# A change to a kernel

A Trainium2 kernel in Tile for eight cores. Each change is traced through the code before it is run; then its result is given, and at the end why.

## The inputs

From the reference program:

~~~python
kernel_name = 'mk_cond_resid_d2_seqx_r2_b13ec0'
~~~

The reference program's inputs, by name, type and shape, before any split over the cores:

~~~text
x: bfloat16 [8, 1024, 512]
cond_512: bfloat16 [8, 256]
L0_cond_weight: bfloat16 [512, 512]
L0_cond_bias: bfloat16 [512]
L0_cond_affine_w: bfloat16 [512, 256]
L0_cond_affine_b: bfloat16 [512]
L1_cond_k_aff_w: bfloat16 [512, 256]
L1_cond_k_aff_b: bfloat16 [512]
L1_cond_k_w: bfloat16 [512, 512]
L1_cond_k_b: bfloat16 [512]
L1_cond_o_aff_w: bfloat16 [512, 256]
L1_cond_o_aff_b: bfloat16 [512]
L1_cond_o_w: bfloat16 [512, 512]
L1_cond_o_b: bfloat16 [512]
~~~

## The kernel

This version passes the check below.

~~~python
import math
from contextlib import ExitStack
from concourse import mybir
from concourse.libnrt import PhysicalAddress, get_dma_mask_from_physical, logical_to_physical_core_id
from concourse.masks import make_identity
F32 = mybir.dt.float32
BF16 = mybir.dt.bfloat16
ACT = mybir.ActivationFunctionType
ALU = mybir.AluOpType
AX = mybir.AxisListType.X
P = 128
B, L, C, H, D = 8, 1024, 512, 16, 32
CT = C // P
CH = 256
NCH = L // CH
NS = 2
CS = CH // 4
NG = 16
ALL = ("core_a", "core_b", "hbm")
SCALE = 1.0 / math.sqrt(D)
BIG = 30000.0
def input_shard_spec():
    return {"x": (ALL, None, None), "cond_512": (ALL, None)}
def kernel(tc, ins, outs):
    nc = tc.nc
    out = outs[0]
    x, cond = ins["x"], ins["cond_512"]
    Ws = [ins["L0_cond_weight"], ins["L1_cond_k_w"], ins["L1_cond_o_w"]]
    As = [ins["L0_cond_affine_w"], ins["L1_cond_k_aff_w"], ins["L1_cond_o_aff_w"]]
    vecs = [ins["L0_cond_affine_b"], ins["L0_cond_bias"], ins["L1_cond_k_aff_b"], ins["L1_cond_k_b"],
            ins["L1_cond_o_aff_b"], ins["L1_cond_o_b"]]
    with ExitStack() as st:
        const = st.enter_context(tc.tile_pool(name="const", bufs=1))
        work = st.enter_context(tc.tile_pool(name="work", bufs=2))
        rcv = st.enter_context(tc.tile_pool(name="rcv", bufs=1))
        psT = st.enter_context(tc.psum_pool(name="psT", bufs=2))
        psX = st.enter_context(tc.psum_pool(name="psX", bufs=3))
        pieces = [(n, 0, P) for n in range(NCH - 1)] + [(NCH - 1, 0, 64), (NCH - 1, 64, P)]
        oall = [const.tile([P, 2, C], BF16, name=f"oall{n}") for n in range(NCH)]
        with tc.manual_schedule():
            body(tc, nc, const, work, psT, psX, oall, x, cond, Ws, As, vecs)
        ev = [rcv.tile([P, B, 2, C], BF16, name=f"ev{n}") for n in range(NCH)]
        pid = nc.sync.partition_id()
        with tc.collective(replica_groups=[list(range(8))], shared_outs=[e[:] for e in ev], sems=2 * len(pieces)) as cc:
            for arm in tc.SwitchCoreId([mybir.EngineType.Pool]):
                rank = arm.logical % 8
                first = arm.logical - rank
                phys = [logical_to_physical_core_id(first + r, arm.node_id_4, trn_type="TRN2") for r in range(8)]
                pa = PhysicalAddress.from_phys(phys[0])
                masks = [get_dma_mask_from_physical(ps, phys[0]) for ps in phys]
                total = [sum(bin(m).count("1") for m in masks[4 * f:4 * f + 4]) for f in range(2)]
                for i, (n, p0, p1) in enumerate(pieces):
                    cc.remote_dma(ev[n][p0:p1, rank], oall[n][p0:p1], remote_sem=cc.sems[2 * i + rank // 4], pid=pa.pnc,
                                  routing_id=pa.rid, dma_engine_mask=masks[rank])
                if rank == 0:
                    for i, (n, p0, p1) in enumerate(pieces):
                        for f in range(2):
                            cc.wait_inc(cc.sems[2 * i + f], total[f], acquire=[ev[n][p0:p1, 4 * f:4 * f + 4]])
            with tc.If(pid == 0):
                for n, p0, p1 in pieces:
                    dst = out[:, CH * n:CH * n + CH, :].rearrange("b (p e) o -> p b (e o)", e=2)
                    for hb in range(2):
                        bs = slice(4 * hb, 4 * hb + 4)
                        nc.sync.dma_start(out=dst[p0:p1, bs], in_=ev[n][p0:p1, bs].rearrange("p b e o -> p b (e o)"))
def body(tc, nc, const, work, psT, psX, oall, x, cond, Ws, As, vecs):
    def tile(shape, dt, name):
        return const.tile(shape, dt, name=name)
    aff = [const.tile([P, CT, 256], BF16, name="aff", bufs=3) for i in range(3)]
    Wn = [const.tile([P, CT, C], BF16, name="Wn", bufs=3) for i in range(3)]
    xs = tile([P, NCH, 2, C], BF16, "xs")
    wbc = tile([P, 256], BF16, "wbc")
    vrow = [tile([8, P], BF16, "vrow0"), tile([12, P], BF16, "vrow1")]
    obr = tile([1, C], BF16, "obr")
    ident = tile([P, P], BF16, "ident")
    ones = tile([P, C], BF16, "ones")
    def ldw(eng, i):
        eng.dma_start(out=Wn[i][:], in_=Ws[i].rearrange("(t p) s -> p t s", p=P))
    def lda(eng, i):
        eng.dma_start(out=aff[i][:], in_=As[i].rearrange("(t p) s -> p t s", p=P))
    def ldv(eng, i):
        r = 4 * (i if i < 2 else i - 2)
        eng.dma_start(out=vrow[i >= 2][r:r + 4, :], in_=vecs[i].rearrange("(t p) -> t p", p=P))
    def ldx(eng, n):
        eng.dma_start(out=xs[:, n], in_=x[0, CH * n:CH * n + CH, :].rearrange("(e p) c -> p e c", p=P))
    warmed = tile([P, CT], F32, "warmed")
    mhalf = tile([P, CT], F32, "mhalf")
    nc.gpsimd.memset(mhalf[:], -0.5)
    nc.vector.memset(ones[:], 1.0)
    make_identity(nc, ident[:])
    wv = Ws[0].rearrange("(t p) s -> p t s", p=P)
    lda(nc.scalar, 0)
    nc.scalar.dma_start(out=Wn[0][:, :, 0:256], in_=wv[:, :, 0:256])
    nc.scalar.activation(warmed[:], mhalf[:], ACT.Exp)
    nc.sync.dma_start(out=wbc[:], in_=cond[0:1, :].to_broadcast([P, 256]))
    ldv(nc.sync, 0)
    ldv(nc.sync, 1)
    nc.sync.dma_start(out=Wn[0][:, :, 256:512], in_=wv[:, :, 256:512])
    ldx(nc.sync, 0)
    lda(nc.sync, 1)
    ldw(nc.sync, 1)
    for i in range(2, 5):
        ldv(nc.sync, i)
    nc.sync.dma_start(out=obr[:], in_=vecs[5].rearrange("(a s) -> a s", a=1))
    ldx(nc.sync, 1)
    lda(nc.sync, 2)
    ldw(nc.sync, 2)
    ldx(nc.sync, 2)
    ldx(nc.sync, 3)
    i16 = tile([P, 16], BF16, "i16")
    blk = tile([P, 8], BF16, "blk")
    mP = tile([P, 4], F32, "mP")
    mB = tile([P, 4], F32, "mB")
    mL = tile([P, 4], F32, "mL")
    B16 = tile([P, P], BF16, "B16")
    E32 = tile([P, D], BF16, "E32")
    vcol = tile([P, 20], F32, "vcol")
    style = tile([P, 3, CT], F32, "style")
    s2 = tile([P, 3, CT], BF16, "s2")
    demod = tile([P, 3, CT], F32, "demod")
    WT = [tile([P, CT, C], BF16, f"WT{i}") for i in range(3)]
    WS = tile([P, CT, C], BF16, "WS")
    Zp = [tile([P, CS, 48], BF16, f"Zp{i}") for i in range(2)]
    x1T = [tile([P, CT, CH], BF16, f"x1T{n}") for n in range(NCH)]
    gains = [1.0 / 16.0, 1.0, 1.0]
    vofs = [0, 8, 16]
    def style_sums(i, t0=0, t1=CT):
        for t in range(t0, t1):
            junk = work.tile([P, 256], BF16, name="junk")
            nc.vector.tensor_tensor_reduce(
                out=junk[:], in0=aff[i][:, t, :], in1=wbc[:], op0=ALU.mult, op1=ALU.add,
                scale=gains[i], scalar=0.0, accum_out=style[:, i, t:t + 1])
    def style_end(i):
        nc.vector.tensor_add(style[:, i, :], style[:, i, :], vcol[:, vofs[i]:vofs[i] + CT])
    def transposes(i, pts):
        for ct in range(CT):
            for ot in range(CT):
                nc.tensor.transpose(pts[ct // 2][:, ct % 2, ot * P:(ot + 1) * P], Wn[i][:, ot, ct * P:(ct + 1) * P],
                                    ident[:])
    def tbanks():
        return [psX.tile([P, 2, C], BF16, name="pX") for _ in range(2)]
    def styled(i, pts):
        for ct, pt in ((0, pts[0]), (2, pts[1]), (1, pts[0]), (3, pts[1])):
            if ct < 2:
                nc.vector.tensor_scalar(out=WT[i][:, ct, :], in0=pt[:, ct % 2, :], scalar1=style[:, i, ct:ct + 1],
                                        scalar2=None, op0=ALU.mult)
            else:
                nc.scalar.activation(WT[i][:, ct, :], pt[:, ct % 2, :], ACT.Copy, scale=style[:, i, ct:ct + 1])
    def squares_s(i, on_act):
        sq = work.tile([P, CT, C], BF16, name="sq")
        nc.vector.tensor_mul(sq[:, 0:2, :], WT[i][:, 0:2, :], WT[i][:, 0:2, :])
        if on_act:
            nc.scalar.activation(sq[:, 2:4, :], WT[i][:, 2:4, :], ACT.Square)
        else:
            nc.vector.tensor_mul(sq[:, 2:4, :], WT[i][:, 2:4, :], WT[i][:, 2:4, :])
        return sq
    def demods(i, sq, rhs):
        pd = psT.tile([P, CT], F32, name="pT")
        for ot in range(CT):
            for ct in range(CT):
                nc.tensor.matmul(pd[:, ot:ot + 1], lhsT=sq[:, ct, ot * P:(ot + 1) * P], rhs=rhs(ct),
                                 start=ct == 0, stop=ct == CT - 1)
        tmp = work.tile([P, CT], F32, name="tmp")
        nc.vector.tensor_scalar(out=tmp[:], in0=pd[:], scalar1=1e-8, scalar2=None, op0=ALU.add)
        nc.gpsimd.tensor_tensor(out=demod[:, i, :], in0=tmp[:], in1=mhalf[:], op=ALU.pow)
    def scaled(i):
        dg = work.tile([P, CT, P], BF16, name="dg", bufs=1)
        for ot in range(CT):
            nc.vector.tensor_scalar(out=dg[:, ot, :], in0=ident[:], scalar1=demod[:, i, ot:ot + 1], scalar2=None,
                                    op0=ALU.mult)
        for ct in range(CT):
            pt = psT.tile([P, 512], F32, name="pT")
            for ot in range(CT):
                nc.tensor.matmul(pt[:, ot * P:(ot + 1) * P], lhsT=Wn[i][:, ot, ct * P:(ct + 1) * P],
                                 rhs=dg[:, ot, :], start=True, stop=True, skip_group_check=True)
            if ct % 2:
                nc.vector.tensor_scalar(out=WT[i][:, ct, :], in0=pt[:], scalar1=style[:, i, ct:ct + 1],
                                        scalar2=None, op0=ALU.mult)
            else:
                nc.scalar.activation(WT[i][:, ct, :], pt[:], ACT.Copy, scale=style[:, i, ct:ct + 1])
    def xpose(n, on_dve=0, xT=None):
        xT = xT or work.tile([P, CT, CH], BF16, name="xT", bufs=3)
        for e in range(2):
            pt = psT.tile([P, CT, P], BF16, name="pT")
            for ct in range(CT):
                nc.tensor.transpose(pt[:, ct, :], xs[:, n, e, ct * P:(ct + 1) * P], ident[:])
            if e < on_dve:
                nc.vector.tensor_copy(out=xT[:, :, e * P:(e + 1) * P], in_=pt[:])
            else:
                nc.scalar.copy(out=xT[:, :, e * P:(e + 1) * P], in_=pt[:])
        return xT
    def evac(out, ps, i, ot, on_dve):
        b = 4 + 8 * i
        if on_dve:
            nc.vector.tensor_scalar(out=out, in0=ps, scalar1=demod[:, i, ot:ot + 1], scalar2=vcol[:, b + ot:b + ot + 1],
                                    op0=ALU.mult, op1=ALU.add)
        else:
            nc.scalar.activation(out, ps, ACT.Identity, bias=vcol[:, b + ot:b + ot + 1], scale=demod[:, i, ot:ot + 1])
    def l0_mm(n, xT, o2, ps=None):
        ps = ps or psT.tile([P, 2, CH], F32, name="pT")
        for k in range(2):
            ot = 2 * o2 + k
            for ct in range(CT):
                nc.tensor.matmul(ps[:, k, :], lhsT=WT[0][:, ct, ot * P:(ot + 1) * P], rhs=xT[:, ct, :],
                                 start=ct == 0, stop=ct == CT - 1)
        return ps
    def l0_evac(ps, o2, dve=()):
        y = work.tile([P, 2, CH], BF16, name="y", bufs=3)
        for k in range(2):
            evac(y[:, k, :], ps[:, k, :], 0, 2 * o2 + k, k in dve)
        return y
    def l0_end(n, xT, o2, y):
        nc.vector.tensor_scalar(out=y[:], in0=y[:], scalar1=-256.0, scalar2=256.0, op0=ALU.max, op1=ALU.min)
        nc.vector.tensor_add(x1T[n][:, 2 * o2:2 * o2 + 2, :], y[:], xT[:, 2 * o2:2 * o2 + 2, :])
    kTs, Lt = {}, {}
    def kproj_mm(n, o2, ps=None):
        if o2 == 0:
            kTs[n] = work.tile([P, CT, CH], BF16, name="kT")
        ps = ps or psT.tile([P, 2, CH], F32, name="pT")
        for k in range(2):
            ot = 2 * o2 + k
            for ct in range(CT):
                nc.tensor.matmul(ps[:, k, :], lhsT=WT[1][:, ct, ot * P:(ot + 1) * P], rhs=x1T[n][:, ct, :],
                                 start=ct == 0, stop=ct == CT - 1)
        return ps
    def kproj_evac(n, o2, ps, on_dve=False):
        for k in range(2):
            ot = 2 * o2 + k
            evac(kTs[n][:, ot, :], ps[:, k, :], 1, ot, on_dve)
    def select(n, s):
        kv = kTs[n][:].rearrange("p i (s c w) -> p i s c w", s=2, c=4)
        ps = psT.tile([P, 4, CT, 32], F32, name="pT")
        for r in range(4):
            for c in range(4):
                nc.tensor.matmul(ps[32 * c:32 * c + 32, r], lhsT=ident[:, 32 * r:32 * r + 32],
                                 rhs=kv[:, :, s, c, :], start=True, stop=True, skip_group_check=True)
        nc.scalar.copy(out=Zp[n % 2][:, 32 * s:32 * s + 32, 0:16].rearrange("p t (i r) -> p r i t", r=4), in_=ps[:])
    def expand(n, s, pool=1):
        Lt[n, s] = work.tile([P, 32, 4, 16], BF16, name="L", bufs=3)
        for c in range(4):
            eng = nc.gpsimd if c < pool else nc.vector
            eng.tensor_scalar(out=Lt[n, s][:, :, c, :], in0=Zp[n % 2][:, 32 * s:32 * s + 32, 0:16],
                                    scalar1=mL[:, c:c + 1], scalar2=None, op0=ALU.mult)
    def scores(n, s):
        px = psX.tile([P, 2, 512], F32, name="pX")
        for g in range(NG):
            for e in range(2):
                t = 32 * s + 2 * g + e
                nc.tensor.matmul(px[64 * e:64 * e + 64, g // 8, 48 * (g % 8):48 * (g % 8) + 48],
                                 lhsT=Lt[n, s][:, 2 * g + e].rearrange("p c j -> p (c j)"), rhs=Zp[n % 2][:, t, :],
                                 start=g % 8 == 0, stop=False, skip_group_check=True)
        return px, px[:, :, 0:384].rearrange("p k (g w) -> p k g w", w=48)
    def maxes(n, s, px, sv):
        nm = work.tile([P, 2, 8], BF16, name="nm", bufs=3)
        nc.vector.tensor_reduce(out=nm[:], in_=sv[:, :, :, 0:16], axis=AX, op=ALU.max, negate=True)
        dm = work.tile([P, NG, 16], BF16, name="dm", bufs=3)
        nc.vector.tensor_tensor(out=dm[:], in0=i16[:].unsqueeze(1).to_broadcast([P, NG, 16]),
                                in1=nm[:].rearrange("p k g -> p (k g)").unsqueeze(2).to_broadcast([P, NG, 16]),
                                op=ALU.mult)
        Vn = V[(NS * n + s) % 3]
        nc.scalar.copy(out=Vn[:, :, 0:32].rearrange("p (k g) d -> p k g d", k=2), in_=sv[:, :, :, 16:48])
        return dm, Vn
    V = [tile([P, NG, 33], BF16, f"V{i}") for i in range(3)]
    def exps(px, sv, dm, Vn):
        for k in range(2):
            nc.tensor.matmul(sv[:, k, :, 0:16], lhsT=B16[:], rhs=dm[:, 8 * k:8 * k + 8, :], start=False, stop=True,
                             skip_group_check=True)
        pbd = work.tile([P, NG, 2, 4, 8], BF16, name="pbd", bufs=3)
        for c in range(4):
            nc.scalar.activation(pbd[:, :, :, c, :].rearrange("p (k g) e i -> p k g i e", k=2),
                                 sv[:, :, :, 0:16].rearrange("p k g (i e) -> p k g i e", e=2), ACT.Exp,
                                 bias=mB[:, c:c + 1], scale=SCALE)
        return px, pbd, Vn
    aTs = {}
    def attn(n, s, px, pbd, Vn):
        if s == 0:
            aTs[n] = work.tile([P, 8, P], BF16, name="aT")
        for g in range(NG):
            for e in range(2):
                es = slice(64 * e, 64 * e + 64)
                nc.tensor.matmul(px[es, g // 8, 33 * (g % 8):33 * (g % 8) + 33],
                                 lhsT=pbd[es, g].rearrange("p e c i -> p (e c i)"), rhs=Vn[es, g, :],
                                 start=True, stop=True, skip_group_check=True)
    def norm(n, s, px):
        av = px[:, :, 0:264].rearrange("p k (g d) -> p k g d", d=33)
        rd = work.tile([P, 2, 8], F32, name="rd")
        nc.vector.reciprocal(rd[:], av[:, :, :, 32])
        an = work.tile([P, 2, 8, D], BF16, name="an")
        nc.vector.tensor_tensor(out=an[:], in0=av[:, :, :, 0:32], in1=rd[:].unsqueeze(3).to_broadcast([P, 2, 8, D]),
                                op=ALU.mult)
        nc.vector.transpose(out=aTs[n][:].rearrange("p i (s c u) -> p s u c i", s=2, c=4)[:, s],
                            in_=an[:].rearrange("p k g d -> p (k g d)"))
    pos = {}
    def resid(n, p0=0, p1=P, po=None):
        if po is None:
            px = psX.tile([P, 2, C], F32, name="pX")
            po = [px[:, 0], px[:, 1]]
        pos[n] = po
        xv = x1T[n][:].rearrange("p f (w g) -> p f g w", g=2)
        for g in range(2):
            nc.tensor.matmul(po[g][p0:p1, :], lhsT=ones[0:1, p0:p1], rhs=obr[:], start=True, stop=False,
                             skip_group_check=True)
            for ft in range(CT):
                nc.tensor.matmul(po[g][p0:p1, ft * P:(ft + 1) * P], lhsT=xv[:, ft, g, p0:p1], rhs=ident[:],
                                 start=False, stop=False, skip_group_check=True)
    def oproj(n, i0, i1, p0=0, p1=P):
        po = pos[n]
        for i in range(i0, i1):
            for g in range(2):
                gs = slice(64 * g, 64 * g + 64)
                w = WT[2] if i % 2 == g else WS
                nc.tensor.matmul(po[g][p0:p1, :], lhsT=aTs[n][gs, i, p0:p1], rhs=w[gs, i // 2, :],
                                 start=False, stop=i == 7, skip_group_check=True)
    def oend(n, p0=0, p1=P):
        po = pos[n]
        nc.scalar.copy(out=oall[n][p0:p1, 0], in_=po[0][p0:p1, :])
        nc.vector.tensor_copy(out=oall[n][p0:p1, 1], in_=po[1][p0:p1, :])
    def one_bank(pool, nm):
        return pool.tile([P, 512], F32, name=nm)
    def half(ps):
        return ps[:].rearrange("p (k t) -> p k t", k=2)
    def spin(ps, k):
        for _ in range(k):
            nc.tensor.matmul(ps, lhsT=ones[:, 0:P], rhs=ones[:], start=True, stop=True, skip_group_check=True)
    with nc.allow_low_precision("sums of one 1 and zeros"):
        nc.vector.tensor_reduce(out=i16[:], in_=ident[:].rearrange("p (a q) -> p q a", q=16), axis=AX, op=ALU.add)
        nc.vector.tensor_reduce(out=blk[:], in_=ident[:].rearrange("p (a q) -> p a q", q=16), axis=AX, op=ALU.add)
        nc.vector.tensor_reduce(out=E32[:], in_=ident[:].rearrange("p (a q) -> p q a", q=D), axis=AX, op=ALU.add)
    nc.vector.tensor_reduce(out=mP[:], in_=blk[:].rearrange("p (a t) -> p t a", t=4), axis=AX, op=ALU.add)
    nc.vector.tensor_scalar(out=mB[:], in0=mP[:], scalar1=BIG, scalar2=-BIG, op0=ALU.mult, op1=ALU.add)
    nc.vector.tensor_reduce(out=mL[:], in_=blk[:].rearrange("p (a t) -> p a t", t=2), axis=AX, op=ALU.add)
    nc.vector.tensor_copy(out=B16[:].rearrange("p (a q) -> p a q", q=16), in_=blk[:].unsqueeze(2).to_broadcast([P, 8, 16]))
    for i in range(3):
        nc.gpsimd.memset(V[i][:, :, 32:33], 1.0)
    def zpack(n):
        nc.gpsimd.tensor_copy(out=Zp[n][:, :, 16:48], in_=E32[:].unsqueeze(1).to_broadcast([P, CS, D]))
    zpack(0)
    spin(one_bank(psT, "pT")[:], 9)
    pv = psT.tile([P, 8], BF16, name="pT")
    nc.tensor.transpose(pv[:], vrow[0][:], ident[0:8, 0:8])
    style_sums(0)
    nc.vector.tensor_copy(out=vcol[:, 0:8], in_=pv[:])
    style_end(0)
    pt = tbanks()
    transposes(0, pt)
    styled(0, pt)
    xT = {0: xpose(0)}
    pb = half(one_bank(psX, "pX"))
    spin(pb.rearrange("p k t -> p (k t)"), 6)
    sq0 = squares_s(0, False)
    style_sums(1, 0, 2)
    pa = l0_mm(0, xT[0], 0)
    demods(0, sq0, lambda ct: ones[:, 0:1])
    style_sums(1, 2, 4)
    pw = psT.tile([P, 12], BF16, name="pT")
    nc.tensor.transpose(pw[:], vrow[1][:], ident[0:12, 0:12])
    nc.vector.tensor_copy(out=vcol[:, 8:20], in_=pw[:])
    style_end(1)
    pt = tbanks()
    transposes(1, pt)
    ya = l0_evac(pa, 0)
    l0_mm(0, xT[0], 1, pb)
    xT[1] = work.tile([P, CT, CH], BF16, name="xT", bufs=3)
    styled(1, pt)
    yb = l0_evac(pb, 1, (0, 1))
    l0_end(0, xT[0], 0, ya)
    l0_end(0, xT[0], 1, yb)
    sq1 = squares_s(1, True)
    xpose(1, 0, xT[1])
    pa, pb = half(one_bank(psX, "pX")), half(one_bank(psX, "pX"))
    spin(pb.rearrange("p k t -> p (k t)"), 4)
    kproj_mm(0, 0, pa)
    demods(1, sq1, lambda ct: ones[:, 0:1])
    kproj_mm(0, 1, pb)
    zpack(1)
    kproj_evac(0, 0, pa)
    kproj_evac(0, 1, pb, True)
    pa, pb = half(one_bank(psX, "pX")), half(one_bank(psX, "pX"))
    l0_mm(1, xT[1], 0, pa)
    select(0, 0)
    expand(0, 0, 0)
    l0_mm(1, xT[1], 1, pb)
    ya = l0_evac(pa, 0)
    select(0, 1)
    yb = l0_evac(pb, 1, (0, 1))
    l0_end(1, xT[1], 0, ya)
    l0_end(1, xT[1], 1, yb)
    style_sums(2)
    style_end(2)
    nc.vector.tensor_mul(s2[:, 2, :], style[:, 2, :], style[:, 2, :])
    sq2 = work.tile([P, CT, C], BF16, name="sq")
    wt2 = tile([P, 2, C], BF16, "wt2")
    pt2 = []
    def sq2_part():
        for ct in range(2):
            nc.scalar.activation(sq2[:, ct, :], pt2[0][:, ct, :], ACT.Square)
        nc.vector.tensor_copy(out=wt2[:], in_=pt2[0][:, 2:4, :])
        nc.gpsimd.tensor_mul(sq2[:, 2:4, :], wt2[:], wt2[:])
    def period(h, prev):
        n, s = divmod(h, 2)
        nxt, nxt2 = n + 1 < NCH, n + 2 < NCH
        px, sv = scores(n, s)
        dm, Vn = maxes(n, s, px, sv)
        if prev:
            attn(*divmod(h - 1, 2), *prev)
        if s == 0:
            if nxt:
                kproj_evac(n + 1, 0, kproj_mm(n + 1, 0))
        elif nxt:
            select(n + 1, 0)
        nxtprev = exps(px, sv, dm, Vn)
        if prev:
            norm(*divmod(h - 1, 2), prev[0])
        if s == 0:
            expand(n, 1, n < 2)
            if nxt:
                kproj_evac(n + 1, 1, kproj_mm(n + 1, 1))
            if n == 0:
                xT[2] = xpose(2, 2)
                pt2.append(psX.tile([P, CT, C], BF16, name="pX"))
                transposes(2, [pt2[0][:, 0:2], pt2[0][:, 2:4]])
                sq2_part()
            elif n == 1:
                scaled(2)
                for g in range(2):
                    gs, gt = slice(64 * g, 64 * g + 64), slice(64 - 64 * g, 128 - 64 * g)
                    nc.sync.dma_start(out=WS[gs], in_=WT[2][gt])
            else:
                resid(n - 1)
                oproj(n - 1, 0, 8 if n == 3 else 4)
                if n == 3:
                    oend(n - 1)
            if n + 3 < NCH:
                xT[n + 3] = xpose(n + 3, 2)
        else:
            if nxt:
                expand(n + 1, 0, n < 1)
            if nxt2:
                ya = l0_evac(l0_mm(n + 2, xT[n + 2], 0), 0)
            if n == 0:
                demods(2, sq2, lambda ct: s2[:, 2, ct:ct + 1])
            elif n == 1:
                resid(0)
                oproj(0, 0, 4)
            elif n == 2:
                oproj(1, 4, 8)
                oend(1)
            if nxt2:
                yb = l0_evac(l0_mm(n + 2, xT[n + 2], 1), 1, (1,))
                l0_end(n + 2, xT[n + 2], 0, ya)
                l0_end(n + 2, xT[n + 2], 1, yb)
            if n == 1:
                oproj(0, 4, 8)
                oend(0)
            if nxt:
                select(n + 1, 1)
        return nxtprev
    prev = None
    for h in range(2 * NCH):
        prev = period(h, prev)
    n = NCH - 1
    resid(n, 0, 64, [one_bank(psT, "pT"), one_bank(psT, "pT")])
    oproj(n, 0, 8, 0, 64)
    attn(n, 1, *prev)
    norm(n, 1, prev[0])
    oend(n, 0, 64)
    resid(n, 64, P, [one_bank(psX, "pX"), one_bank(psX, "pX")])
    oproj(n, 0, 8, 64, P)
    oend(n, 64, P)
~~~

## The check

Each version is built for the chip and then run in the instruction-level simulator with its race detector on. The run must end, and the outputs must be finite and agree with the reference within bounds. A version can fail by a data race, a semaphore race, a deadlock, NaN or inf, wrong values, a read of memory that it has not written, or a refusal by the build. The simulator fills memory that was never written with NaN and refuses most reads of bytes that still belong to an earlier tile. Tile gives a tile its slot at its first write; tiles of one tag take their slots in the order in which the code first writes them, while other ready work may be reordered; a deadlock over slots is found when the kernel is built. The race detector takes semaphore waits and drains, with what follows from them, as order. Queue order serves between TensorE's matmuls and transposes, except in the row-tile case below; on another engine it does not order a compute instruction's write after an earlier compute instruction's read, whatever the distance. It also counts as data races, when nothing orders them, two engines on one PSUM bank and 32-partition quadrant, reads included; two matmuls from different row tiles of one tiling mode into one bank and quadrant; and two Pool instructions in which different Q7 cores both read or both write the same 16 partitions, the cores being counted from each operand's start partition. A wait on an engine's compute instruction covers its earlier compute instructions. Most reads of SBUF or PSUM bytes last written under another tensor's name are refused, padding included.

## Change 1, to the kernel above

~~~diff
--- before.py
+++ after.py
@@ -33,8 +33,8 @@
         const = st.enter_context(tc.tile_pool(name="const", bufs=1))
         work = st.enter_context(tc.tile_pool(name="work", bufs=2))
         rcv = st.enter_context(tc.tile_pool(name="rcv", bufs=1))
-        psT = st.enter_context(tc.psum_pool(name="psT", bufs=2))
-        psX = st.enter_context(tc.psum_pool(name="psX", bufs=3))
+        psT = st.enter_context(tc.psum_pool(name="psT", bufs=4))
+        psX = st.enter_context(tc.psum_pool(name="psX", bufs=2))
         pieces = [(n, 0, P) for n in range(NCH - 1)] + [(NCH - 1, 0, 64), (NCH - 1, 64, P)]
         oall = [const.tile([P, 2, C], BF16, name=f"oall{n}") for n in range(NCH)]
         with tc.manual_schedule():
@@ -70,7 +70,7 @@
     xs = tile([P, NCH, 2, C], BF16, "xs")
     wbc = tile([P, 256], BF16, "wbc")
     vrow = [tile([8, P], BF16, "vrow0"), tile([12, P], BF16, "vrow1")]
-    obr = tile([1, C], BF16, "obr")
+    obr = tile([P, C], BF16, "obr")
     ident = tile([P, P], BF16, "ident")
     ones = tile([P, C], BF16, "ones")
     def ldw(eng, i):
@@ -100,12 +100,12 @@
     ldw(nc.sync, 1)
     for i in range(2, 5):
         ldv(nc.sync, i)
-    nc.sync.dma_start(out=obr[:], in_=vecs[5].rearrange("(a s) -> a s", a=1))
     ldx(nc.sync, 1)
     lda(nc.sync, 2)
     ldw(nc.sync, 2)
     ldx(nc.sync, 2)
     ldx(nc.sync, 3)
+    nc.sync.dma_start(out=obr[:], in_=vecs[5].rearrange("(a s) -> a s", a=1).to_broadcast([P, C]))
     i16 = tile([P, 16], BF16, "i16")
     blk = tile([P, 8], BF16, "blk")
     mP = tile([P, 4], F32, "mP")
@@ -137,7 +137,7 @@
                 nc.tensor.transpose(pts[ct // 2][:, ct % 2, ot * P:(ot + 1) * P], Wn[i][:, ot, ct * P:(ct + 1) * P],
                                     ident[:])
     def tbanks():
-        return [psX.tile([P, 2, C], BF16, name="pX") for _ in range(2)]
+        return [psT.tile([P, 2, C], BF16, name="pT") for _ in range(2)]
     def styled(i, pts):
         for ct, pt in ((0, pts[0]), (2, pts[1]), (1, pts[0]), (3, pts[1])):
             if ct < 2:
@@ -234,12 +234,13 @@
                 nc.tensor.matmul(ps[32 * c:32 * c + 32, r], lhsT=ident[:, 32 * r:32 * r + 32],
                                  rhs=kv[:, :, s, c, :], start=True, stop=True, skip_group_check=True)
         nc.scalar.copy(out=Zp[n % 2][:, 32 * s:32 * s + 32, 0:16].rearrange("p t (i r) -> p r i t", r=4), in_=ps[:])
-    def expand(n, s, pool=1):
-        Lt[n, s] = work.tile([P, 32, 4, 16], BF16, name="L", bufs=3)
+    Lb = [tile([P, 32, 4, 16], BF16, f"L{i}") for i in range(3)]
+    def expand(n, s, on_pool):
+        Lt[n, s] = lt = Lb[(2 * n + s) % 3]
         for c in range(4):
-            eng = nc.gpsimd if c < pool else nc.vector
-            eng.tensor_scalar(out=Lt[n, s][:, :, c, :], in0=Zp[n % 2][:, 32 * s:32 * s + 32, 0:16],
-                                    scalar1=mL[:, c:c + 1], scalar2=None, op0=ALU.mult)
+            eng = nc.gpsimd if c in on_pool else nc.vector
+            qs = slice(32 * c, 32 * c + 32)
+            eng.tensor_copy(out=lt[qs, :, c, :], in_=Zp[n % 2][qs, 32 * s:32 * s + 32, 0:16])
     def scores(n, s):
         px = psX.tile([P, 2, 512], F32, name="pX")
         for g in range(NG):
@@ -290,18 +291,16 @@
         nc.vector.transpose(out=aTs[n][:].rearrange("p i (s c u) -> p s u c i", s=2, c=4)[:, s],
                             in_=an[:].rearrange("p k g d -> p (k g d)"))
     pos = {}
-    def resid(n, p0=0, p1=P, po=None):
-        if po is None:
-            px = psX.tile([P, 2, C], F32, name="pX")
-            po = [px[:, 0], px[:, 1]]
-        pos[n] = po
+    def resid(n, p0=0, p1=P, po=None, bias=False):
+        pos[n] = po = po or [one_bank(psT, "pT"), one_bank(psT, "pT")]
         xv = x1T[n][:].rearrange("p f (w g) -> p f g w", g=2)
         for g in range(2):
-            nc.tensor.matmul(po[g][p0:p1, :], lhsT=ones[0:1, p0:p1], rhs=obr[:], start=True, stop=False,
-                             skip_group_check=True)
+            if bias:
+                nc.tensor.matmul(po[g][p0:p1, :], lhsT=ones[0:1, p0:p1], rhs=obr[0:1, :], start=True, stop=False,
+                                 skip_group_check=True)
             for ft in range(CT):
                 nc.tensor.matmul(po[g][p0:p1, ft * P:(ft + 1) * P], lhsT=xv[:, ft, g, p0:p1], rhs=ident[:],
-                                 start=False, stop=False, skip_group_check=True)
+                                 start=ft == 0 and not bias, stop=False, skip_group_check=True)
     def oproj(n, i0, i1, p0=0, p1=P):
         po = pos[n]
         for i in range(i0, i1):
@@ -310,6 +309,9 @@
                 w = WT[2] if i % 2 == g else WS
                 nc.tensor.matmul(po[g][p0:p1, :], lhsT=aTs[n][gs, i, p0:p1], rhs=w[gs, i // 2, :],
                                  start=False, stop=i == 7, skip_group_check=True)
+    def oend_bias(n):
+        for g in range(2):
+            nc.vector.tensor_add(oall[n][:, g], pos[n][g][:], obr[:])
     def oend(n, p0=0, p1=P):
         po = pos[n]
         nc.scalar.copy(out=oall[n][p0:p1, 0], in_=po[0][p0:p1, :])
@@ -334,6 +336,8 @@
     def zpack(n):
         nc.gpsimd.tensor_copy(out=Zp[n][:, :, 16:48], in_=E32[:].unsqueeze(1).to_broadcast([P, CS, D]))
     zpack(0)
+    for lt in Lb:
+        nc.gpsimd.memset(lt[:], 0.0)
     spin(one_bank(psT, "pT")[:], 9)
     pv = psT.tile([P, 8], BF16, name="pT")
     nc.tensor.transpose(pv[:], vrow[0][:], ident[0:8, 0:8])
@@ -350,6 +354,7 @@
     style_sums(1, 0, 2)
     pa = l0_mm(0, xT[0], 0)
     demods(0, sq0, lambda ct: ones[:, 0:1])
+    zpack(1)
     style_sums(1, 2, 4)
     pw = psT.tile([P, 12], BF16, name="pT")
     nc.tensor.transpose(pw[:], vrow[1][:], ident[0:12, 0:12])
@@ -366,34 +371,29 @@
     l0_end(0, xT[0], 1, yb)
     sq1 = squares_s(1, True)
     xpose(1, 0, xT[1])
-    pa, pb = half(one_bank(psX, "pX")), half(one_bank(psX, "pX"))
+    pa, pb = half(one_bank(psT, "pT")), half(one_bank(psX, "pX"))
     spin(pb.rearrange("p k t -> p (k t)"), 4)
     kproj_mm(0, 0, pa)
     demods(1, sq1, lambda ct: ones[:, 0:1])
     kproj_mm(0, 1, pb)
-    zpack(1)
     kproj_evac(0, 0, pa)
     kproj_evac(0, 1, pb, True)
-    pa, pb = half(one_bank(psX, "pX")), half(one_bank(psX, "pX"))
+    pa, pb = half(one_bank(psT, "pT")), half(one_bank(psT, "pT"))
     l0_mm(1, xT[1], 0, pa)
     select(0, 0)
-    expand(0, 0, 0)
+    expand(0, 0, (3,))
     l0_mm(1, xT[1], 1, pb)
     ya = l0_evac(pa, 0)
+    yb = l0_evac(pb, 1)
     select(0, 1)
-    yb = l0_evac(pb, 1, (0, 1))
     l0_end(1, xT[1], 0, ya)
-    l0_end(1, xT[1], 1, yb)
-    style_sums(2)
-    style_end(2)
-    nc.vector.tensor_mul(s2[:, 2, :], style[:, 2, :], style[:, 2, :])
     sq2 = work.tile([P, CT, C], BF16, name="sq")
     wt2 = tile([P, 2, C], BF16, "wt2")
-    pt2 = []
-    def sq2_part():
-        for ct in range(2):
-            nc.scalar.activation(sq2[:, ct, :], pt2[0][:, ct, :], ACT.Square)
-        nc.vector.tensor_copy(out=wt2[:], in_=pt2[0][:, 2:4, :])
+    def square2():
+        pts = tbanks()
+        transposes(2, pts)
+        nc.scalar.activation(sq2[:, 0:2, :], pts[0][:], ACT.Square)
+        nc.vector.tensor_copy(out=wt2[:], in_=pts[1][:])
         nc.gpsimd.tensor_mul(sq2[:, 2:4, :], wt2[:], wt2[:])
     def period(h, prev):
         n, s = divmod(h, 2)
@@ -402,23 +402,25 @@
         dm, Vn = maxes(n, s, px, sv)
         if prev:
             attn(*divmod(h - 1, 2), *prev)
+        if h == 0:
+            l0_end(1, xT[1], 1, yb)
         if s == 0:
+            if prev:
+                norm(*divmod(h - 1, 2), prev[0])
             if nxt:
-                kproj_evac(n + 1, 0, kproj_mm(n + 1, 0))
-        elif nxt:
-            select(n + 1, 0)
-        nxtprev = exps(px, sv, dm, Vn)
-        if prev:
-            norm(*divmod(h - 1, 2), prev[0])
-        if s == 0:
-            expand(n, 1, n < 2)
-            if nxt:
-                kproj_evac(n + 1, 1, kproj_mm(n + 1, 1))
+                k0 = kproj_mm(n + 1, 0)
+                k1 = kproj_mm(n + 1, 1)
+                kproj_evac(n + 1, 0, k0)
+                kproj_evac(n + 1, 1, k1)
+            out = exps(px, sv, dm, Vn)
+            expand(n, 1, (0, 1, 2, 3) if n < 2 else ())
+            if nxt2:
+                xT[n + 2] = xpose(n + 2, 2)
             if n == 0:
-                xT[2] = xpose(2, 2)
-                pt2.append(psX.tile([P, CT, C], BF16, name="pX"))
-                transposes(2, [pt2[0][:, 0:2], pt2[0][:, 2:4]])
-                sq2_part()
+                square2()
+                style_sums(2)
+                style_end(2)
+                nc.vector.tensor_mul(s2[:, 2, :], style[:, 2, :], style[:, 2, :])
             elif n == 1:
                 scaled(2)
                 for g in range(2):
@@ -428,41 +430,43 @@
                 resid(n - 1)
                 oproj(n - 1, 0, 8 if n == 3 else 4)
                 if n == 3:
-                    oend(n - 1)
-            if n + 3 < NCH:
-                xT[n + 3] = xpose(n + 3, 2)
+                    oend_bias(n - 1)
         else:
             if nxt:
-                expand(n + 1, 0, n < 1)
-            if nxt2:
-                ya = l0_evac(l0_mm(n + 2, xT[n + 2], 0), 0)
+                select(n + 1, 0)
+            if n == 2:
+                oproj(1, 4, 8)
+            out = exps(px, sv, dm, Vn)
             if n == 0:
                 demods(2, sq2, lambda ct: s2[:, 2, ct:ct + 1])
-            elif n == 1:
-                resid(0)
-                oproj(0, 0, 4)
-            elif n == 2:
-                oproj(1, 4, 8)
-                oend(1)
+            if nxt:
+                expand(n + 1, 0, (0, 1, 2, 3) if n < 2 else ())
+            norm(*divmod(h - 1, 2), prev[0])
+            if n == 2:
+                oend_bias(1)
             if nxt2:
-                yb = l0_evac(l0_mm(n + 2, xT[n + 2], 1), 1, (1,))
+                pa = l0_mm(n + 2, xT[n + 2], 0)
+                pb = l0_mm(n + 2, xT[n + 2], 1)
+                ya = l0_evac(pa, 0)
+                yb2 = l0_evac(pb, 1, (1,))
                 l0_end(n + 2, xT[n + 2], 0, ya)
-                l0_end(n + 2, xT[n + 2], 1, yb)
-            if n == 1:
-                oproj(0, 4, 8)
-                oend(0)
+                l0_end(n + 2, xT[n + 2], 1, yb2)
             if nxt:
                 select(n + 1, 1)
-        return nxtprev
+            if n == 1:
+                resid(0)
+                oproj(0, 0, 8)
+                oend_bias(0)
+        return out
     prev = None
     for h in range(2 * NCH):
         prev = period(h, prev)
     n = NCH - 1
-    resid(n, 0, 64, [one_bank(psT, "pT"), one_bank(psT, "pT")])
+    resid(n, 0, 64, bias=True)
     oproj(n, 0, 8, 0, 64)
     attn(n, 1, *prev)
     norm(n, 1, prev[0])
     oend(n, 0, 64)
-    resid(n, 64, P, [one_bank(psX, "pX"), one_bank(psX, "pX")])
+    resid(n, 64, P, bias=True)
     oproj(n, 0, 8, 64, P)
     oend(n, 64, P)
~~~

### Trace

1. Hunks in order.
   - PSUM pools become `psT` bufs 4 and `psX` bufs 2.
   - `obr` becomes [P, C], loaded last on sync with a broadcast.
   - `tbanks` moves to tag pT.
   - `expand` copies 32-partition blocks into three constant buffers `Lb`, on Pool or Vector.
   - `resid` always uses two pT banks, with an optional bias matmul. `oend_bias` is new.
   - Pool memsets of `Lb` are added and `zpack(1)` is earlier.
   - The prologue moves `pa`/`pb` to pT, but for the `pb` of `kproj_mm(0, 1, pb)`, which stays on pX.
   - `square2` replaces `sq2_part`, and style 2 moves into period 0.
   - `period` is reordered, and the tail passes `bias=True`.

2. PSUM space. The largest pT tile is [P,512] F32 or [P,2,C] BF16, 2 KiB, so four slots take four banks. The largest pX tile is [P,2,512] F32, two banks, so two slots take four. Eight in all, which is the whole PSUM.

3. Do two pX slots deadlock? `px` of period h lives from `scores(h)` to `norm(h)` in period h+1. At h=0 one is live; at h=1 there are two until `norm(0,0)`. At h=2 `scores(1,0)` needs the slot of h=0, whose last access came in period 1. At h=7 the slot of h=5 was ended by `norm(2,1)` at the start of period 6. `resid` no longer takes pX. The prologue's two pX tiles are evacuated before period 0. No cycle.

4. Do four pT slots deadlock? In the prologue, `pa` is live across `pd`, `pw` and the two `tbanks`, whose transposes precede `l0_evac(pa, 0)`; only three are live together, and that evacuation waits on nothing from those transposes. Next, `pa`, the select tile and `pb` make three. At h=3 come select, `pa`, `pb`, select, then `resid(0)`'s two. At h=4 `resid(1)` holds two into h=5, where `select(3, 0)` adds one before `oend_bias(1)`. The tail takes two and then two. No more than four are live.

5. `resid` flags. Without bias, `start=ft == 0 and not bias` clears the bank's bits on the first 128 columns. The other three matmuls meet clear bits and overwrite; `oproj` then accumulates on set bits. The Trainium skill's PSUM page gives exactly this: `first_mm` clears the whole bank of the written quadrants. The bias for n=0..2 arrives in `nc.vector.tensor_add(oall[n][:, g], pos[n][g][:], obr[:])`, one PSUM input and one SBUF input, which is legal. For n=3 the row `obr[0:1, :]` supplies it in both halves.

6. Is the new `expand` the same function? `mL[p,c]` is 1 exactly where p//32 == c, so the old product kept block c only. The new code writes `lt[qs, :, c, :]` with qs = 32c..32c+32 over a zeroed buffer. Every use of a buffer writes the same positions, so the zeros survive. Buffer (2n+s)%3: h=1 fills index 2, h=2 fills index 3%3=0, last read by `scores(0,0)`. Values agree.

7. Order of data in `period`. At h=0 `l0_end(1, xT[1], 1, yb)` precedes `kproj_mm(1, ...)`. The name `yb` is body's, because the inner variable is `yb2`. `s2` is formed at h=0 and read by `demods(2, ...)` at h=1. `scaled(2)` at h=2 finds demod 2, and WS is used from h=3. `norm(0,1)` at h=2 precedes `oproj(0,0,8)` at h=3. `norm(1,1)` opens h=4 before `oproj(1,0,4)`. aT has two slots: aT[2] is first written by `norm(2,0)` at h=5, after oproj(0). All hold.

8. SBUF. Three 4 KiB L buffers move from work to const, and `obr` keeps 1 KiB per partition. No growth worth a sum.

9. Pool instructions with a start partition other than 0. All earlier Pool work covers partitions 0 to 127, so core k stays on 16k. Now `eng.tensor_copy(out=lt[qs, :, c, :], in_=Zp[n % 2][qs, ...])` starts at 32, 64 or 96. Under the check's counting from the operand start, block c=1 puts core 0 on partitions 32-47, where a full-width instruction uses core 2. Which neighbours are unordered?

10. First trip: `expand(0, 0, (3,))`. The Pool instruction before it is the pow of `demods(1)`. The copy waits for ScalarE's select copy, which follows `kproj_evac`, which needs demod 1 from that pow. The pow and everything before it on Pool, memsets and zpack included, are therefore covered. Ordered.

11. Next: `expand(0, 1, (0,1,2,3))` at h=0. Among the four blocks and the earlier c=3 block, cores 0 and 1 always serve the same groups, so nothing conflicts. The next Pool instruction is `nc.gpsimd.tensor_mul(sq2[:, 2:4, :], wt2[:], wt2[:])`, full width: core 2 reads and writes partitions 32-47, which core 0 read and wrote in block c=1. Does anything order them? The multiply waits for VectorE's `wt2` copy, hence for PE's transposes into `pts`, and for the old `sq` slot, last read by PE in `demods(0)`. The only reader of `Lt[0,1]` is `scores(0,1)` at h=1, later on PE. No instruction of PE, ScalarE or VectorE between them waits for block c=1. Tile draws waits from overlapping bytes, and L, Zp[0], wt2 and sq2 do not overlap. The GPSIMD page says consecutive Pool instructions are no barrier between cores.

12. A second place: at h=1 the pow of `demods(2)` is full width, and `expand(1, 0, (0,1,2,3))` follows it. That expand waits for ScalarE's copy in `select(1,0)`, which is before the pow and independent of it. Again cores 2 and 0 meet on partitions 32-47 without a wait.

13. Weighing. Slots, values, flags and bytes close. The open finding is step 11: by the check's wording, different Q7 cores both read and both write the same 16 partitions with no order. The bytes differ, so a detector that compares only bytes would let it through, and a builder that adds waits for this case would too; the printed lines show neither. Values would stay right in the simulator. The forecast is a data race between the Pool copies of `expand(0,1)` and the `sq2` multiply.

Verdict before the run: it fails with a data race (chance of passing: 36 in 100).

### Result

The version passed the check.

## Why change 1 passed

A near version read memory that it had not written, or went out of bounds:

~~~text
concourse.bass_interp.WorkerFailure: Worker process crashed during simulation: 1 (exit code 1), 2 (exit code 1), 3 (exit code 1), 4 (exit code 1), 5 (exit code 1), 6 (exit code 1), 7 (exit code 1), 8 (exit code 1)
Worker 1 raised RuntimeError: Attempt to read data for sbuf tensor Zp1_171 (id: 41) accessed memory that's partially uninitialized
(The other workers' errors are in this exception's `raised`, and on stderr.)
~~~

From that version to this one:

~~~diff
--- before.py
+++ after.py
@@ -355,4 +355,5 @@
     pa = l0_mm(0, xT[0], 0)
     demods(0, sq0, lambda ct: ones[:, 0:1])
+    zpack(1)
     style_sums(1, 2, 4)
     pw = psT.tile([P, 12], BF16, name="pT")
~~~

The easiest place to break was the moved `zpack(1)`. Change 1 deletes it after `kproj_mm(0, 1, pb)`; only the new line after `demods(0, sq0, lambda ct: ones[:, 0:1])` puts it back. `zpack` is the sole writer of columns 16:48 of `Zp[1]`. `select` fills only `0:16`, yet `scores` takes `rhs=Zp[n % 2][:, t, :]`, all 48 columns. Reads of `Zp[1]` as `rhs` start with `scores(1, 0)` at h=2, long after the early Pool copy, and Tile draws the wait from the overlapping bytes.

The near version differs by that one line. Its message names `Zp1_171` as "partially uninitialized". That fits a tile whose 0:16 was written and whose 16:48 was not; the reader is likely a `scores(1, 0)` matmul, since the message names no instruction. The deciding rule is the check's: most reads of memory never written are refused.

The other risks close as the trace says: two `pX` slots of two banks and four `pT` slots fill the eight banks, `start=ft == 0 and not bias` opens each `resid` group that has no bias matmul (the bias matmul's `start=True` opens the others), and the zeros laid in `Lb` survive because each use writes the same diagonal blocks.

The trace in hindsight. Steps 11 to 13 went wrong. They took "L, Zp[0], wt2 and sq2 do not overlap" to mean that no wait stands between block c=1 of `expand(0,1)` and `nc.gpsimd.tensor_mul(sq2[:, 2:4, :], wt2[:], wt2[:])`, and forecast a race from that. The core counting in step 9 is right. What was assumed without checking is that Tile's waits come from overlapping bytes alone, although Tile is said to generate all semaphores. The second place, `demods(2)`'s pow against `expand(1, 0, ...)` in step 12, stands in the passing version as well and was not reported. Whether a wait or the detector's comparison accounts for that is not shown, and the simulator's pass settles nothing for the chip.

Step 1 says that `zpack(1)` "is earlier" and step 10 counts zpack among the ordered Pool work, but no step asked which columns of `Zp[1]` it alone writes. Listing the writers of `Zp[1]` columns 16:48 would have shown that a single line carries them.

To carry over. When a change moves an initialising call, list the writers of each column range that the first full-width read takes; here a matmul reads 48 columns of which `select` writes only 16.
